# A change to a kernel

A Trainium2 kernel in raw Bass. Each change is traced through the code before it is run; then its result is given, and at the end why.

## The inputs

The reference program's inputs, by name, type and shape:

~~~text
x: float32 [4, 256, 256]
ctx_1024: float32 [4, 256, 128]
mask_BxS2_bf1: bool [4, 256]
L0_attn_ln_w: float32 [256]
L0_attn_ln_b: float32 [256]
L0_attn_W_in: float32 [256, 768]
L0_attn_W_out: float32 [256, 256]
L0_xattn_Wq: float32 [128, 128]
L0_xattn_bq: float32 [128]
L0_xattn_Wk: float32 [128, 128]
L0_xattn_bk: float32 [128]
L0_ffn_norm_w: float32 [256]
L0_ffn_gate_w: float32 [32, 256]
L0_ffn_w13: float32 [32, 256, 256]
L0_ffn_w2: float32 [32, 128, 256]
L0_ffn_shared_gate_w: float32 [256, 128]
L0_ffn_shared_up_w: float32 [256, 128]
L0_ffn_shared_down_w: float32 [128, 256]
L1_attn_norm_w: float32 [256]
L1_attn_in_proj_w: float32 [1024, 256]
L1_attn_conv_w: float32 [512, 1, 4]
L1_attn_conv_b: float32 [512]
L1_attn_x_proj_w: float32 [33, 512]
L1_attn_dt_w: float32 [512, 1]
L1_attn_dt_b: float32 [512]
L1_attn_A_log: float32 [512, 16]
L1_attn_D_param: float32 [512]
L1_attn_out_proj_w: float32 [256, 512]
L1_xattn_Wq: float32 [256, 2048]
L1_xattn_Wk: float32 [128, 1024]
L1_xattn_Wv: float32 [128, 1024]
L1_xattn_Wo: float32 [2048, 256]
L1_ffn_Wr: float32 [256, 8]
L1_ffn_Wg: float32 [8, 256, 176]
L1_ffn_Wu: float32 [8, 256, 176]
L1_ffn_Wd: float32 [8, 176, 256]
L1_ffn_Sg: float32 [256, 704]
L1_ffn_Su: float32 [256, 704]
L1_ffn_Sd: float32 [704, 256]
L1_ffn_Wsg: float32 [256, 1]
~~~

## The kernel

This version passes the check below. Parts that the changes do not touch are left out, as marked.

~~~python
from contextlib import ExitStack
import numpy as np
import concourse.bass as bass
from concourse import mybir
F32 = mybir.dt.float32
BF16 = mybir.dt.bfloat16
U32 = mybir.dt.uint32
U8 = mybir.dt.uint8
ALU = mybir.AluOpType
ACT = mybir.ActivationFunctionType
AX = mybir.AxisListType
EXP_LN = "natural_log_exp_and_others"
P = 128
B, S, D = 4, 256, 256
T = B * S
TILES = T // P
TPB = S // P
DB = D // P
C = 128
LN_EPS = 1e-5
H0, DH0 = 16, D // 16
E0, K0, I0 = 32, 4, 128
CAP = 2 * T * K0 // E0
ROT = DH0 // 2
DI, NST, KC = 512, 16, 4
IB = DI // P
HALF = 512
NHALF = T // HALF
BPH = HALF // S
# ... lines 30 to 46 left out
        for tt in range(TPB):
# ... lines 48 to 64 left out
UPB = HKV * TPB
# ... lines 66 to 69 left out
def side_work():
# ... lines 71 to 73 left out
    for b in range(B):
        u0 = b * UPB
        first = u0 - UPB + 2 if b else -1
# ... lines 77 to 90 left out
        self.engine, self.book, self.n = engine, book, 0
# ... lines 92 to 96 left out
def decoder(nc, ins, out, known):
    book = {}
    def at(*step):
        return known[step] if known is not None else 1
    ctx = ExitStack()
    with ctx:
        def sb(name, shape, dt=F32):
            return ctx.enter_context(nc.sbuf_tensor(name, shape, dt))
        def sem(name):
            return ctx.enter_context(nc.semaphore(name))
        X = sb("X", [P, TILES, D])
        XS = sb("XS", [P, 2 * TPB, D])
# ... lines 109 to 113 left out
        ident = sb("ident", [P, P])
# ... lines 115 to 117 left out
        iota32 = iota_e[:, :]
# ... lines 119 to 124 left out
                def take(shape, dt=F32):
                    n = int(np.prod(shape))
                    words = n if dt in (F32, U32) else -(-n // (2 if dt == BF16 else 4))
                    a = used[tag]
                    used[tag] += words
                    assert used[tag] <= size, (name, tag, used[tag])
                    v = whole[:, a:a + words]
                    if dt != F32:
                        v = v.bitcast(dt)
                    if len(shape) == 1:
                        return v
                    names = "abcd"[:len(shape)]
                    return v.rearrange(f"p ({' '.join(names)}) -> p {' '.join(names)}",
                                       **dict(zip(names, shape)))
# ... lines 139 to 141 left out
        take = ping("A")
# ... lines 143 to 156 left out
        cx = take([TILES, C])
        q0, k0 = take([T]), take([T])
        en = take([S])
        m0, s0 = take([TILES]), take([TILES])
        xTb = take([2, DB, S])
        XSb = take([TPB, D])
        take = pong("C")
        nwb = take([D])
# ... lines 165 to 170 stand in the diff
        tri, ones = take([P], BF16), take([P], BF16)
# ... lines 172 to 182 stand in the diff
        G = take([4, 2, D])
# ... lines 184 to 190 stand in the diff
        wip, wxp, wop = take([DB, 2 * DI]), take([IB, 33]), take([IB, D])
        cw, cb, dtw, dtb, dpar, alog, Aneg = (take([IB, KC]), take([IB]), take([IB]), take([IB]), take([IB]),
                                              take([IB, NST]), take([IB, NST]))
        selbc = take([2 * NST * P], BF16).rearrange("p (n m) -> p n m", m=P)
        xTd = take([DB, HALF])
        xi = take([IB, BPH, S + KC - 1])
# ... lines 197 to 206 left out
        take = pong("E")
# ... lines 208 to 221 left out
        take = ping("F")
# ... lines 223 to 228 left out
        take = pong("F")
        xTf = take([NHALF, DB, HALF])
        lg, pr, sp1, rp = take([TILES, E1 + 1]), take([TILES, E1]), take([TILES]), take([TILES])
        np8, tp8, ti8, tif = take([TILES]), take([TILES, 8]), take([TILES, 8], U32), take([TILES, 2])
        cc, c2 = take([TILES, E1 + 1]), take([TILES, E1])
        chb, cmb = take([E1 + 1 + 1], BF16), take([E1 + 1 + 1], BF16)
        c27 = take([TILES, 27])
# ... lines 236 to 239 left out
        PS = ctx.enter_context(nc.psum_tensor("PS", [P, 8, 512], F32))
        def bank(i, n=1):
            return PS[:, i:i + n, :]
        h_dram = nc.dram_tensor("h_dram", (T, D), F32, kind="Internal").ap()
        eo_dram = nc.dram_tensor("eo_dram", (E0 * CAP, D), F32, kind="Internal").ap()
        slots_dram = nc.dram_tensor("slots_dram", (E0 * CAP, 1), U32, kind="Internal").ap()
        pe_done, act_done = sem("pe_done"), sem("act_done")
        dve_done, pool_done = sem("dve_done"), sem("pool_done")
        PEs, ACs, VEs, POs = Steps("pe", book), Steps("act", book), Steps("dve", book), Steps("pool", book)
        x_in, ctx_in, attn_w_in, xattn_w_in = sem("x_in"), sem("ctx_in"), sem("attn_w_in"), sem("xattn_w_in")
        moe_w_in, const_in, mamba_w_in, xattn1_w_in = sem("moe_w_in"), sem("const_in"), sem("mamba_w_in"), sem("xattn1_w_in")
        ffn1_w_in = sem("ffn1_w_in")
        expert_in = [sem(f"expert_in{i}") for i in range(NW)]
        h_stored = [sem(f"h_stored{i}") for i in range(2 * TPB)]
# ... lines 254 to 260 stand in the diff
        block = ctx.enter_context(nc.Block())
        @block.sync
        def _(sp):
            xv = ins["x"].rearrange("b (t p) d -> p (b t) d", p=P)
            for b in range(B):
                sp.dma_start(X[:, TPB * b:TPB * b + TPB, :], xv[:, TPB * b:TPB * b + TPB, :]).then_inc(x_in, 16)
            sp.dma_start(cx, ins["ctx"].rearrange("b (t p) d -> p (b t) d", p=P)).then_inc(ctx_in, 16)
            sp.dma_start(ident[:, :], ins["ident"]).then_inc(const_in, 16)
# ... lines 269 to 275 left out
            sp.dma_start(iota32, ins["iota32"]).then_inc(const_in, 16)
            sp.dma_start(tri, ins["tri"]).then_inc(const_in, 16)
            sp.dma_start(tokid, ins["tokid"]).then_inc(const_in, 16)
            sp.dma_start(nwb, ins["norm_w"].partition_broadcast(P)).then_inc(const_in, 16)
            sp.dma_start(gw, ins["gate_wT"].rearrange("(k p) n -> p k n", p=P)).then_inc(moe_w_in, 16)
# ... lines 281 to 290 left out
            for t in range(TILES):
                sp.wait_ge(dve_done, at("dve", "C.h", t))
                sp.dma_start(h_dram[t * P:(t + 1) * P, :], XS[:, t % (2 * TPB), :]).then_inc(h_stored[t % 4], 16)
            sp.wait_ge(scattered, 16 * TILES * K0)
            sp.dma_start(tab[0:2 * E0, :], slots_dram.rearrange("(j p) o -> j (p o)", p=P)).then_inc(table_in, 16)
# ... lines 296 to 299 left out
            for dst, name in ((wxp, "x_projT"), (wop, "out_projT"), (cw, "conv_w"), (cb, "conv_b"), (dtw, "dt_w"),
# ... lines 301 to 304 left out
                sp.dma_start(dst, src).then_inc(mamba_w_in, 16)
# ... lines 306 to 314 left out
            for i in range(2):
                sp.wait_ge(eo_stored[i], 16 * E0 // 2)
# ... lines 317 to 332 left out
            for t in range(0, TILES, 4):
                sp.wait_ge(dve_done, at("dve", "F.x", t + 3))
                sp.dma_start(ov[:, t:t + 4, :], X[:, t:t + 4, :]).then_inc(out_stored, 16)
            sp.wait_ge(out_stored, 16 * 2)
        @block.gpsimd
        def _(pool):
            POs(nc.gpsimd.memset(zero1, 0).then_inc(pool_done, 1), "zeros")
            POs(nc.gpsimd.memset(Va, 0.0).then_inc(pool_done, 1), "A.V")
            POs(nc.gpsimd.memset(ones, 1.0).then_inc(pool_done, 1), "ones")
# ... lines 342 to 345 left out
                    for w, to, frm, n in ((0, 3, 0, 2), (0, 5, 0, 1), (1, 4, 0, 2), (1, 2, 0, 1)):
                        POs(nc.gpsimd.tensor_copy(st[:, w, :, to * DH0:(to + n) * DH0], st[:, w, :, frm * DH0:(frm + n) * DH0])
                            .then_inc(pool_done, 1), "A.stack", b, tt)
# ... lines 349 to 355 stand in the diff
                        in_=tokid[:, t:t + 1], in_offset=None,
                        bounds_check=E0 * CAP - 1, oob_is_err=False).then_inc(scattered, 16)
            for i in range(4):
                pool.wait_ge(h_stored[i], 16 * TILES // 4)
            pool.wait_ge(dve_done, at("dve", "C.slot_tok"))
            for j in range(2 * E0):
                if j >= 8:
                    pool.wait_ge(pe_done, at("pe", "C.xT", j // 2 - 4))
                nc.gpsimd.indirect_dma_start(
                    out=G[:, (j // 2) % 4, j % 2, :], out_offset=None, in_=h_dram,
                    in_offset=bass.IndirectOffsetOnAxis(ap=slot_tok[:, j:j + 1], axis=0),
                    bounds_check=T - 1, oob_is_err=False).then_inc(gathered[(j // 2) % 4], 16)
            pool.wait_ge(pe_done, at("pe", "B.end"))
            pool.wait_ge(dve_done, at("dve", "B.end"))
            pool.wait_ge(act_done, at("act", "B.end"))
            POs(nc.gpsimd.memset(xi[:, :, :, 0:KC - 1], 0.0).then_inc(pool_done, 1), "D.pad")
# ... lines 372 to 384 stand in the diff
                    POs(nc.gpsimd.memset(dA[:, r, :, 0:HALF:S], 0.0).then_inc(pool_done, 1), "D.zero", hf, r)
                for n in range(NST):
                    s = hf * NST + n
# ... lines 388 to 391 left out
                    POs(nc.gpsimd.tensor_tensor(
                        hbuf(s), dtu, bn.rearrange("p (o n) -> p o n", o=1).broadcast_to((P, IB, HALF)),
                        ALU.mult).then_inc(pool_done, 1), "D.Bu", s)
            book[("pool", "D.end")] = POs.n
        @block.scalar
        def _(act):
            a = nc.scalar
            def ln(name, b, second):
                act.wait_ge(dve_done, at("dve", name + ".mv", b))
                t0 = TPB * b
                var = mv[:, t0:t0 + TPB, 1]
                ACs(a.activation(lnv[:, 0, t0:t0 + TPB], var, ACT.Ln, bias=LN_EPS).then_inc(act_done, 1))
                if second:
                    ACs(a.activation(lnv[:, 1, t0:t0 + TPB], var, ACT.Ln, bias=LN_EPS * second, scale=1.0 + second).then_inc(act_done, 1))
                act.wait_ge(act_done, ACs.n)
                k = 2 if second else 1
                ACs(a.activation(rstd[:, 0:k, t0:t0 + TPB], lnv[:, 0:k, t0:t0 + TPB], ACT.Exp, scale=-0.5).then_inc(act_done, 1),
# ... lines 409 to 476 left out
                        ACs(a.activation(attT[:, t // 2, :, (t % 2) * P:(t % 2) * P + P],
                                         bank(6)[:, 0, 0:2 * P].rearrange("p (m n) -> p m n", m=2), ACT.Copy).then_inc(act_done, 1), "map", t)
            def rows_b(b):
# ... lines 480 to 486 stand in the diff
                if b + 1 < B:
                    rows_b(b + 1)
                    if b + 2 == B:
                        book[("act", "B.end")] = ACs.n
                ln("C", b, 1e-6)
                for t in range(TPB * b, TPB * b + TPB):
# ... lines 493 to 499 stand in the diff
                act.wait_ge(pe_done, at("pe", "C.sgu", hf))
                if hf:
                    act.wait_ge(dve_done, at("dve", "C.sact", hf - 1))
                ACs(a.activation(sgs, bank(4)[:, 0, :], ACT.Silu).then_inc(act_done, 1), "C.sgs", hf)
            for e in range(E0):
# ... lines 505 to 507 left out
                ACs(a.activation(sg[:, e % 2, :], bank(2 + e % 2)[:, 0, 0:CAP], ACT.Silu).then_inc(act_done, 1), "C.sg", e)
# ... lines 509 to 515 left out
            for b in range(BPH):
# ... lines 517 to 523 left out
            def d_inner(hf, m):
# ... lines 525 to 529 left out
                ACs(a.activation(xi[:, m, :, KC - 1:], src.rearrange("p (b s) -> p b s", b=BPH), ACT.Copy).then_inc(act_done, 1))
# ... lines 531 to 586 left out
            for i in range(-1, LAST_STEP + 1):
# ... lines 588 to 602 left out
                for kind, b, *w in side.get(i, []):
# ... lines 604 to 615 left out
                    elif kind == "queries":
# ... lines 617 to 620 left out
                        ACs(a.activation(QE[:, c % 3], bank(7)[:, 0, :].rearrange("p (h s) -> p h s", h=GR), ACT.Copy,
                                         scale=float(P) ** -0.5).then_inc(act_done, 1), "E.queries", b, w[0])
# ... lines 623 to 643 left out
        def _(dve):
            v = nc.vector
            def ln(name, b, second, residual):
                t0 = TPB * b
                for t in range(t0, t0 + TPB):
                    VEs(v.bn_stats(stats[:, t, :], X[:, t, :]).then_inc(dve_done, 1))
# ... lines 650 to 652 left out
            def ln_apply(name, b, second, residual, free, rows=XS):
                t0 = TPB * b
# ... lines 655 to 657 left out
                for t in range(t0, t0 + TPB):
                    VEs(v.tensor_scalar(rows[:, t % rows.shape[1], :], X[:, t, :], mv[:, t, 0:1], rstd[:, 1 if second else 0, t:t + 1],
                                        ALU.subtract, ALU.mult).then_inc(dve_done, 1), name + ".xs", b)
                if residual:
                    for t in range(t0, t0 + TPB):
                        VEs(v.tensor_scalar(XN[:, t % TPB, :], X[:, t, :], mv[:, t, 0:1], rstd[:, 0, t:t + 1],
                                            ALU.subtract, ALU.mult).then_inc(dve_done, 1))
                    dve.wait_ge(dve_done, VEs.n)
                    for t in range(t0, t0 + TPB):
                        VEs(v.tensor_tensor(X[:, t, :], X[:, t, :], XN[:, t % TPB, :], ALU.add).then_inc(dve_done, 1), name + ".res", b)
            def add_to_x(t, psum, *step):
                VEs(v.tensor_tensor(X[:, t, :], X[:, t, :], psum, ALU.add).then_inc(dve_done, 1), *step)
# ... lines 670 to 674 left out
            VEs(v.tensor_copy(identb, ident[:, :]).then_inc(dve_done, 1), "identb")
# ... lines 676 to 680 left out
            def pieces(b, tt):
# ... lines 682 to 686 left out
                VEs(v.tensor_tensor(t1, qk[:, :, :, 0:ROT], table(0, 0, ROT), ALU.mult).then_inc(dve_done, 1))
                VEs(v.tensor_tensor(t2[:, :, :, 0:ROT:2], qk[:, :, :, 1:ROT:2], table(1, 0, ROT // 2), ALU.mult).then_inc(dve_done, 1))
                VEs(v.tensor_tensor(t2[:, :, :, 1:ROT:2], qk[:, :, :, 0:ROT:2], table(1, 1, ROT // 2), ALU.mult).then_inc(dve_done, 1))
                VEs(v.tensor_scalar(R[:, 0, :, ROT:], qk[:, 0, :, ROT:], DH0 ** -0.5, None, ALU.mult).then_inc(dve_done, 1))
                VEs(v.tensor_copy(R[:, 1, :, ROT:], qk[:, 1, :, ROT:]).then_inc(dve_done, 1), "A.qk", b, tt)
                dve.wait_ge(dve_done, VEs.n)
                VEs(v.tensor_tensor(R[:, :, :, 0:ROT], t1, t2, ALU.add).then_inc(dve_done, 1))
# ... lines 694 to 707 left out
            for i in range(-1, LAST0 + 1):
# ... lines 709 to 718 left out
                if 0 <= n < UNITS0:
                    dve.wait_ge(act_done, at("act", "A.P", n))
                    VEs(v.reciprocal(ria[:, n % 3, :], rsa[:, n % 3, :]).then_inc(dve_done, 1))
                    dve.wait_ge(dve_done, VEs.n)
                    for j in range(2):
                        VEs(v.tensor_scalar(Pa[:, n % 3, j, :], Pa[:, n % 3, j, :], ria[:, n % 3, j:j + 1], None, ALU.mult)
# ... lines 725 to 731 left out
                for kind, t in maps.get(i, []):
                    if kind == "energy":
                        dve.wait_ge(pe_done, at("pe", "en", t))
                        VEs(v.tensor_reduce(m0[:, t:t + 1], bank(6)[:, 0, 0:S], AX.X, ALU.max, negate=True).then_inc(dve_done, 1), "m0", t)
                    elif kind == "scale":
                        dve.wait_ge(act_done, at("act", "en", t))
                        VEs(v.reciprocal(s0[:, t:t + 1], s0[:, t:t + 1]).then_inc(dve_done, 1))
                        dve.wait_ge(dve_done, VEs.n)
                        VEs(v.tensor_scalar(en, en, s0[:, t:t + 1], None, ALU.mult).then_inc(dve_done, 1), "enn", t)
            def rows_b(b):
                ln("B", b, False, False)
                def free():
                    if b:
                        dve.wait_ge(pe_done, at("pe", "B.xT", b - 1))
                ln_apply("B", b, False, False, free, rows=XSb)
            dve.wait_ge(dve_done, VEs.n)
            dve.wait_ge(const_in, 16 * N_CONST)
            rows_b(0)
            for b in range(B):
# ... lines 751 to 757 stand in the diff
                dve.wait_ge(dve_done, VEs.n)
                ln("C", b, True, True)
                def free(b=b):
                    if b < 2:
                        dve.wait_ge(pe_done, at("pe", "A.rows", B - 1))
                    else:
                        dve.wait_ge(pe_done, at("pe", "C.hT", TPB * (b - 2) + 1))
                        for i in range(TPB):
                            dve.wait_ge(h_stored[(TPB * b + i) % 4], 16)
# ... lines 767 to 804 stand in the diff
                if hf:
                    dve.wait_ge(pe_done, at("pe", "C.sout", hf - 1))
                VEs(v.tensor_tensor(acs, sgs, bank(5)[:, 0, :], ALU.mult).then_inc(dve_done, 1), "C.sact", hf)
# ... lines 808 to 811 left out
                if hf == 0:
                    dve.wait_ge(table_in, 16)
                    VEs(v.tensor_copy(tabf[0:2 * E0, :], tab[0:2 * E0, :]).then_inc(dve_done, 1), "C.tabf")
                    dve.wait_ge(pe_done, at("pe", "C.tabT"))
                    VEs(v.tensor_copy(slot_tok, bank(0)[:, 0, 0:2 * E0]).then_inc(dve_done, 1), "C.slot_tok")
            def gated(e):
# ... lines 818 to 820 left out
                VEs(v.tensor_tensor(ac[:, e % 2, :], sg[:, e % 2, :], bank(2 + e % 2)[:, 0, CAP:2 * CAP], ALU.mult).then_inc(dve_done, 1),
# ... lines 822 to 828 left out
            turned(1)
            for e in range(E0):
                gated(e)
# ... lines 832 to 840 stand in the diff
                def free():
                    if b < BPH:
                        dve.wait_ge(pe_done, at("pe", "C.hT", TILES - 1))
                        for i in range(4):
                            dve.wait_ge(h_stored[i], 16 * TILES // 4)
# ... lines 846 to 848 left out
            def conv(hf, m):
                dve.wait_ge(act_done, at("act", "D.xi", hf, m))
                um = us[:, hf, m, :].rearrange("p (b s) -> p b s", b=BPH)
                for k in range(KC - 1):
                    if k:
                        dve.wait_ge(dve_done, VEs.n)
                    VEs(v.scalar_tensor_tensor(out=um, in0=xi[:, m, :, k:k + S], scalar=cw[:, m, k:k + 1], in1=um,
                                               op0=ALU.mult, op1=ALU.add).then_inc(dve_done, 1), "D.conv", hf, m)
            dve.wait_ge(act_done, at("act", "D.A"))
            VEs(v.tensor_scalar(Aneg, Aneg, -1.0, None, ALU.mult).then_inc(dve_done, 1), "D.A")
            dve.wait_ge(mamba_w_in, 16 * N_MAMBA)
            VEs(v.tensor_copy(wdt, wxp[:, :, 32:33].broadcast_to((P, IB, P))).then_inc(dve_done, 1), "D.wdt")
            for b in range(BPH):
# ... lines 862 to 868 stand in the diff
                conv(0, m)
            book[("dve", "C.end")] = VEs.n
            for b in range(BPH, B):
                ln("D", b, True, True)
            for hf in range(NHALF):
# ... lines 874 to 890 left out
                for m in range(IB):
                    if hf and m == 0:
                        dve.wait_ge(act_done, at("act", "D.dA", hf * NST - 1))
                    VEs(v.tensor_scalar(dt[:, m, :], bank(6)[:, 0, :], dtw[:, m:m + 1], dtb[:, m:m + 1], ALU.mult, ALU.add).then_inc(dve_done, 1), "D.v", hf, m)
                for m in range(IB):
                    dve.wait_ge(act_done, at("act", "D.sp", hf, m))
                    VEs(v.scalar_tensor_tensor(out=dt[:, m, :], in0=dt[:, m, :], scalar=0.0, in1=e1[:, m, :], op0=ALU.max, op1=ALU.add).then_inc(dve_done, 1))
                    dve.wait_ge(dve_done, VEs.n)
                    VEs(v.tensor_tensor(dtu[:, m, :], dt[:, m, :], u[:, m, :], ALU.mult).then_inc(dve_done, 1), "D.dtu", hf, m)
# ... lines 900 to 903 left out
                for n in range(NST):
# ... lines 905 to 908 left out
                    VEs(v.tensor_tensor_scan(h.rearrange(flat), dA[:, s % 2].rearrange(flat), h.rearrange(flat), 0.0,
                                             ALU.mult, ALU.add).then_inc(dve_done, 1), "D.scan", s)
                    dve.wait_ge(dve_done, VEs.n)
                    dve.wait_ge(pe_done, at("pe", "D.C", s))
                    VEs(v.tensor_tensor(h, h, bank(4 + s % 2).broadcast_to((P, IB, HALF)), ALU.mult).then_inc(dve_done, 1), "D.hC", s)
# ... lines 914 to 916 left out
                def skip(m):
                    dve.wait_ge(pe_done, at("pe", "D.y", hf, m))
                    VEs(v.scalar_tensor_tensor(out=u[:, m, :], in0=u[:, m, :], scalar=dpar[:, m:m + 1], in1=bank(m)[:, 0, :],
                                               op0=ALU.mult, op1=ALU.add).then_inc(dve_done, 1), "D.yu", hf, m)
                def gate(m):
                    dve.wait_ge(dve_done, at("dve", "D.yu", hf, m))
                    dve.wait_ge(act_done, at("act", "D.sz", hf, m))
                    VEs(v.tensor_tensor(sz[:, m, :], sz[:, m, :], u[:, m, :], ALU.mult).then_inc(dve_done, 1), "D.yz", hf, m)
# ... lines 925 to 937 left out
            VEs(v.tensor_scalar(mrowb[0:1, :], mrow[0:1].rearrange("p b s -> p (b s)"), 1.0, -NEG, ALU.subtract, ALU.mult).then_inc(dve_done, 1), "E.mrow")
            VEs(v.tensor_reduce(mflag, vfl, AX.X, ALU.max).then_inc(dve_done, 1))
# ... lines 940 to 949 left out
            for i in range(-1, LAST_STEP + 1):
# ... lines 951 to 960 left out
                if 0 <= n < UNITS:
                    b = unit(n)[0]
                    dve.wait_ge(act_done, at("act", "E.P", n))
                    VEs(v.reciprocal(rie[:, n % 3, :], rse[:, n % 3, :]).then_inc(dve_done, 1))
                    dve.wait_ge(dve_done, VEs.n)
                    for j in range(GR):
                        VEs(v.tensor_scalar(Pe[:, n % 3, j, :], Pe[:, n % 3, j, :], rie[:, n % 3, j:j + 1], mflag[:, b:b + 1],
                                            ALU.mult, ALU.mult).then_inc(dve_done, 1), "E.Pn", n)
# ... lines 969 to 992 left out
            for t in range(TILES):
                dve.wait_ge(pe_done, at("pe", "F.logits", t))
                VEs(v.tensor_copy(lg[:, t, :], bank(2 + t % 2)[:, 0, 0:E1 + 1]).then_inc(dve_done, 1), "F.lg", t)
                dve.wait_ge(dve_done, VEs.n)
                VEs(v.tensor_reduce(np8[:, t:t + 1], lg[:, t, 0:E1], AX.X, ALU.max, negate=True).then_inc(dve_done, 1), "F.max", t)
                dve.wait_ge(act_done, at("act", "F.pr", t))
                VEs(v.reciprocal(rp[:, t:t + 1], sp1[:, t:t + 1]).then_inc(dve_done, 1))
                VEs(v.tensor_scalar(cc[:, t, E1:], lg[:, t, E1:], 1.0, None, ALU.add).then_inc(dve_done, 1))
                dve.wait_ge(dve_done, VEs.n)
                VEs(v.tensor_scalar(pr[:, t, :], pr[:, t, :], rp[:, t:t + 1], None, ALU.mult).then_inc(dve_done, 1))
# ... lines 1003 to 1010 left out
                VEs(v.tensor_scalar(cc[:, t, 0:E1], iota8, tif[:, t, 0:1], tp8[:, t, 0:1], ALU.is_equal, ALU.mult).then_inc(dve_done, 1))
                VEs(v.tensor_scalar(c2[:, t, :], iota8, tif[:, t, 1:2], tp8[:, t, 1:2], ALU.is_equal, ALU.mult).then_inc(dve_done, 1))
                dve.wait_ge(dve_done, VEs.n)
                VEs(v.tensor_tensor(cc[:, t, 0:E1], cc[:, t, 0:E1], c2[:, t, :], ALU.add).then_inc(dve_done, 1))
# ... lines 1015 to 1026 left out
            for hf in range(NHALF):
                for f in range(FB):
# ... lines 1029 to 1031 left out
                    VEs(v.tensor_tensor(tf[0:m, n % 2, :], sgf[0:m, n % 2, :], bank(2 + n % 2)[0:m, 0, :], ALU.mult).then_inc(dve_done, 1))
# ... lines 1033 to 1035 left out
                    VEs(v.tensor_tensor(acf[0:m, n % 3, :], tf[0:m, n % 2, :], bank(4 + n % 2)[0:m, 0, :], ALU.mult).then_inc(dve_done, 1), "F.act", n)
# ... lines 1037 to 1040 left out
        def _(pe):
            te = nc.tensor
            def mm(dst, lhsT, rhs, start=True, stop=True, **kw):
                return te.matmul(dst, lhsT, rhs, start=start, stop=stop, **kw)
# ... lines 1045 to 1060 left out
            for i in range(-1, LAST0 + 1):
# ... lines 1062 to 1093 left out
                for kind, b, *w in side.get(i, []):
# ... lines 1095 to 1103 left out
                    elif kind == "turn":
# ... lines 1105 to 1107 left out
                        for h in range(8):
                            last = te.transpose(pb[:, h * P:h * P + P], stack[:, tt, qk, 8 * half + h, :], identb)
                    else:
                        pe.wait_ge(act_done, at("act", "A.cT", TPB * b + w[0]))
                        for g in range(4):
                            last = mm(bank(7)[:, 0, 0:D], CTa[:, g, :], w_out[:, g, :], g == 0, g == 3)
                    PEs(last.then_inc(pe_done, 1), "A." + kind, b, *w)
                for kind, t in maps.get(i, []):
                    if kind == "context":
                        emptied(6, ("act", "context", t))
                        for j in range(4):
                            last = te.transpose(bank(6)[:, 0, j * P:j * P + P], cx[:, 4 * t + j, :], ident[:, :])
                        PEs(last.then_inc(pe_done, 1), "context", t)
                    elif kind == "qk":
                        emptied(6, ("act", "map.qk", t))
                        PEs(mm(bank(6)[:, 0, :], (wq0, wk0)[t // 2], ctxT[:, 512 * (t % 2):512 * (t % 2) + 512]).then_inc(pe_done, 1), "map.qk", t)
                    elif kind == "energy":
                        emptied(6, ("act", "en", t))
                        b = t // 2
                        PEs(mm(bank(6)[:, 0, 0:S], q0[:, t * P:t * P + P], k0[:, b * S:b * S + S]).then_inc(pe_done, 1), "en", t)
                    elif kind == "turn":
                        emptied(6, ("act", "map", t))
                        pe.wait_ge(dve_done, at("dve", "enn", t))
                        for m in range(2):
                            last = te.transpose(bank(6)[:, 0, m * P:m * P + P], en[:, m * P:m * P + P], ident[:, :])
                        PEs(last.then_inc(pe_done, 1), "map", t)
            def rows_b(b):
                if b:
                    pe.wait_ge(act_done, at("act", "B.xT", b - 1))
                transposes(bank(6)[:, 0, :].rearrange("p (k n) -> p k n", k=DB), "B", b, ("B.xT", b), rows=XSb)
                pe.wait_ge(act_done, at("act", "B.xT", b))
                if b:
                    pe.wait_ge(dve_done, at("dve", "B.x", b - 1, 1))
# ... lines 1141 to 1175 stand in the diff
                for w in range(2):
                    for k in range(DB):
                        last = mm(bank(4 + w)[:, 0, :], sgu[:, k, w * I0:w * I0 + I0], hT[:, k, hf * HALF:hf * HALF + HALF], k == 0, k == DB - 1)
                PEs(last.then_inc(pe_done, 1), "C.sgu", hf)
                pe.wait_ge(dve_done, at("dve", "C.sact", hf))
                for tt in range(HALF // P):
                    last = mm(bank(6 + tt // 2)[:, 0, (tt % 2) * D:(tt % 2) * D + D], acs[:, tt * P:tt * P + P], sdn)
                PEs(last.then_inc(pe_done, 1), "C.sout", hf)
                if hf == 0:
                    pe.wait_ge(dve_done, at("dve", "C.tabf"))
                    PEs(te.transpose(bank(0)[:, 0, 0:2 * E0], tabf[0:2 * E0, :], ident[0:2 * E0, 0:2 * E0]).then_inc(pe_done, 1), "C.tabT")
            def expert_rows(e):
# ... lines 1188 to 1190 left out
                for s in range(2):
                    for k in range(DB):
                        last = te.transpose(bank(e % 2)[:, 0, k * CAP + s * P:k * CAP + s * P + P], G[:, e % 4, s, k * P:k * P + P], ident[:, :])
                PEs(last.then_inc(pe_done, 1), "C.xT", e)
            def expert_up(e):
# ... lines 1196 to 1199 left out
                for w in range(2):
                    for k in range(DB):
                        last = mm(bank(2 + e % 2)[:, 0, w * CAP:w * CAP + CAP], w13[:, e % NW, k, w * I0:w * I0 + I0], XTc[:, e % 2, k, :],
# ... lines 1203 to 1221 left out
            pe.wait_ge(act_done, at("act", "C.eo", E0 - 1))
# ... lines 1223 to 1230 left out
            def product_in(dst, m, *step):
                for k in range(DB):
                    last = mm(dst, wip[:, k, m * P:m * P + P], xTd[:, k, :], k == 0, k == DB - 1)
# ... lines 1234 to 1240 left out
            for hf in range(NHALF):
                for m in range(IB):
                    pe.wait_ge(act_done, at("act", "D.u", hf, m))
                    mm(bank(7)[0:33, 0, :], wxp[:, m, :], us[:, hf, m, :], m == 0, m == IB - 1)
                    last = mm(bank(6)[:, 0, :], wdt[:, m, :], us[:, hf, m, :], m == 0, m == IB - 1)
# ... lines 1246 to 1254 left out
                def spread_b(s):
                    if s % NST and s < end:
                        pe.wait_ge(act_done, at("act", "D.Bb", s - 1))
                    if s < end:
                        PEs(mm(bank(6)[:, 0, :], selbc[0:96, s % NST, :], xs3[0:96, :]).then_inc(pe_done, 1), "D.B", s)
                def spread_c(s):
                    if s < end:
                        PEs(mm(bank(4 + s % 2)[:, 0, :], selbc[0:96, NST + s % NST, :], xs3[0:96, :]).then_inc(pe_done, 1), "D.C", s)
                first = hf * NST
# ... lines 1264 to 1271 stand in the diff
                        pe.wait_ge(act_done, at("act", "D.sz", hf, IB - 1))
                    for m in range(IB):
                        last = mm(bank(m)[:, 0, :], ident[:, :], hbuf(s)[:, m, :], s == first, s == end - 1)
# ... lines 1275 to 1291 left out
                for m in range(IB):
                    pe.wait_ge(dve_done, at("dve", "D.yz", hf, m))
                    for tt in range(HALF // P):
                        last = mm(bank(4 + tt // 2)[:, 0, (tt % 2) * D:(tt % 2) * D + D], sz[:, m, tt * P:tt * P + P], wop[:, m, :],
# ... lines 1296 to 1303 left out
            def item(kind, b, w=()):
# ... lines 1305 to 1314 left out
                elif kind == "values":
                    o = b * S + (w[0] // 2) * P
                    PEs(mm(bank(7)[:, 0, :], ctxT[:, o:o + P], wv1[:, (w[0] % 2) * 512:(w[0] % 2) * 512 + 512]).then_inc(pe_done, 1), *step)
# ... lines 1318 to 1330 left out
            for i in range(-1, LAST_STEP + 1):
                if 0 <= i < UNITS:
# ... lines 1333 to 1338 left out
                    dst = bank(i % 3)[:, 0, :]
# ... lines 1340 to 1376 left out
            def weights_turned(t):
# ... lines 1378 to 1380 left out
                PEs(te.transpose(bank(4 + t % 2)[0:27, 0, 0:P], c27[:, t, :], ident[:, :]).then_inc(pe_done, 1), "F.cT", t)
            for t in range(TILES):
# ... lines 1383 to 1388 left out
                PEs(last.then_inc(pe_done, 1), "F.logits", t)
# ... lines 1390 to 1392 left out
            pe.wait_ge(act_done, at("act", "F.cT", TILES - 1))
            def up(n):
# ... lines 1395 to 1401 left out
                PEs(mm(bank(4 + n % 2)[0:m, 0, :], sel27[0:27, f * P:f * P + m], cT[0:27, hf * HALF:hf * HALF + HALF]).then_inc(pe_done, 1), "F.gu", n)
# ... lines 1403 to 1416 left out
def kernel(**inputs):
# ... lines 1418 to 1435 left out
    tri = (np.arange(P)[:, None] < np.arange(P)[None, :]).astype(bf)
# ... lines 1437 to 1472 left out
~~~

## The check

Each version is built for the chip and then run in the instruction-level simulator with its race detector on. The run must end, and the outputs must be finite and agree with the reference within bounds. A version can fail by a data race, a semaphore race, a deadlock, NaN or inf, wrong values, a read of memory that it has not written, or a refusal by the build. The simulator fills memory that was never written with NaN and refuses most reads of bytes that still belong to an earlier tile. The race detector takes semaphore waits and drains, with what follows from them, as order. Queue order serves between TensorE's matmuls and transposes, except in the row-tile case below; on another engine it does not order a compute instruction's write after an earlier compute instruction's read, whatever the distance. It also counts as data races, when nothing orders them, two engines on one PSUM bank and 32-partition quadrant, reads included; two matmuls from different row tiles of one tiling mode into one bank and quadrant; and two Pool instructions in which different Q7 cores both read or both write the same 16 partitions, the cores being counted from each operand's start partition. A wait on an engine's compute instruction covers its earlier compute instructions. Most reads of SBUF or PSUM bytes last written under another tensor's name are refused, padding included.

## Change 1, to the kernel above

~~~diff
--- before.py
+++ after.py
@@ -165,6 +165,7 @@
         gw = take([DB, E0])
         sgu, sdn = take([DB, 2 * I0]), take([D])
         NW = 6
+        NY = 4
         w13, w2 = take([NW, DB, 2 * I0]), take([NW, D])
         hT = take([DB, T])
         tokid = take([TILES], U32)
@@ -172,11 +173,11 @@
         top8, idx8 = take([TILES, 8]), take([TILES, 8], U32)
         negm, ex4, sm4 = take([TILES]), take([TILES, K0]), take([TILES])
         w4 = take([TILES, K0])
-        idf = take([K0])
-        oh, ohp = take([K0, E0]), take([K0, E0])
+        idf = take([TPB * K0])
+        oh, ohp = take([TPB, K0, E0]), take([TPB, K0, E0])
         sel_tile = take([TILES, E0], BF16)
-        posk, over, base = take([K0]), take([K0]), take([K0])
-        rowf, slotf = take([K0]), take([K0])
+        posk, over, base = take([TPB * K0]), take([TPB * K0]), take([TPB * K0])
+        rowf, slotf = take([TPB * K0]), take([TPB * K0])
         row, slot = take([TILES, K0], U32), take([TILES, K0], U32)
         tab, tabf = take([P], U32), take([P])
         slot_tok = take([2 * E0], U32)
@@ -184,7 +185,7 @@
         XTc = take([2, DB, CAP])
         sg, ac = take([2, CAP]), take([2, CAP])
         EO = take([2, 2, D])
-        Y = take([2, K0, D])
+        Y = take([NY, K0, D])
         sgs, acs = take([HALF]), take([HALF])
         zero1 = take([64], U32)
         take = ping("D")
@@ -254,7 +255,7 @@
         table_clear, scattered, table_in = sem("table_clear"), sem("scattered"), sem("table_in")
         gathered = [sem(f"gathered{i}") for i in range(4)]
         eo_stored = [sem(f"eo_stored{i}") for i in range(2)]
-        y_in = [sem(f"y_in{i}") for i in range(2)]
+        y_in = [sem(f"y_in{i}") for i in range(NY)]
         out_stored = sem("out_stored")
         N_X, N_CONST, N_ATTN, N_XATTN, N_MOE, N_MAMBA, N_XATTN1, N_FFN1 = 4, 7, 2, 3, 4, 10, 6, 5
         ahead = mamba_ahead()
@@ -349,7 +350,7 @@
             pool.wait_ge(table_clear, 16)
             pool.wait_ge(const_in, 16 * N_CONST)
             for t in range(TILES):
-                pool.wait_ge(dve_done, at("dve", "C.slot", t))
+                pool.wait_ge(dve_done, at("dve", "C.slot", t // TPB))
                 for k in range(K0):
                     nc.gpsimd.indirect_dma_start(
                         out=slots_dram, out_offset=bass.IndirectOffsetOnAxis(ap=slot[:, t, k:k + 1], axis=0),
@@ -372,13 +373,13 @@
             for i in range(2):
                 pool.wait_ge(eo_stored[i], 16 * E0 // 2)
             for t in range(TILES):
-                if t >= 2:
-                    pool.wait_ge(dve_done, at("dve", "C.comb", t - 2))
+                if t >= NY:
+                    pool.wait_ge(dve_done, at("dve", "C.comb", t - NY))
                 for k in range(K0):
                     nc.gpsimd.indirect_dma_start(
-                        out=Y[:, t % 2, k, :], out_offset=None, in_=eo_dram,
+                        out=Y[:, t % NY, k, :], out_offset=None, in_=eo_dram,
                         in_offset=bass.IndirectOffsetOnAxis(ap=row[:, t, k:k + 1], axis=0),
-                        bounds_check=E0 * CAP - 1, oob_is_err=False).then_inc(y_in[t % 2], 16)
+                        bounds_check=E0 * CAP - 1, oob_is_err=False).then_inc(y_in[t % NY], 16)
             for hf in range(NHALF):
                 pool.wait_ge(dve_done, at("dve", "D.dtu", hf, IB - 1))
                 for r in range(2):
@@ -480,7 +481,7 @@
                 ln("B", b, None)
                 act.wait_ge(pe_done, at("pe", "B.xT", b))
                 if b >= 2:
-                    act.wait_ge(pe_done, at("pe", "B.out", b - 2))
+                    act.wait_ge(pe_done, at("pe", "B.out", b - 2, 1))
                 ACs(a.activation(xTb[:, b % 2], bank(6)[:, 0, :].rearrange("p (k n) -> p k n", k=DB), ACT.Copy).then_inc(act_done, 1), "B.xT", b)
             rows_b(0)
             for b in range(B):
@@ -493,7 +494,8 @@
                     act.wait_ge(pe_done, at("pe", "C.hT", t))
                     ACs(a.activation(hT[:, :, t * P:t * P + P], bank(t % 2)[:, 0, 0:2 * P].rearrange("p (k n) -> p k n", k=DB),
                                      ACT.Copy).then_inc(act_done, 1), "C.hT", t)
-                    act.wait_ge(dve_done, at("dve", "C.top", t))
+                act.wait_ge(dve_done, at("dve", "C.top", b))
+                for t in range(TPB * b, TPB * b + TPB):
                     ACs(a.activation(ex4[:, t, :], top8[:, t, 0:K0], ACT.Exp, bias=negm[:, t:t + 1],
                                      accum_out=sm4[:, t:t + 1]).then_inc(act_done, 1), "C.ex4", t)
             for hf in range(NHALF):
@@ -751,7 +753,7 @@
                 if b + 1 < B:
                     rows_b(b + 1)
                 for tt in range(TPB):
-                    dve.wait_ge(pe_done, at("pe", "B.out", b))
+                    dve.wait_ge(pe_done, at("pe", "B.out", b, TPB - 1))
                     add_to_x(TPB * b + tt, bank(7)[:, 0, tt * D:tt * D + D], "B.x", b, tt)
                 if b == B - 1:
                     book[("dve", "B.end")] = VEs.n
@@ -767,38 +769,42 @@
                 ln_apply("C", b, True, True, free)
                 for t in range(TPB * b, TPB * b + TPB):
                     VEs(v.tensor_tensor(XS[:, t % 4, :], XS[:, t % 4, :], nwb, ALU.mult).then_inc(dve_done, 1), "C.h", t)
-                for t in range(TPB * b, TPB * b + TPB):
+                t0, tend = TPB * b, TPB * b + TPB
+                for t in range(t0, tend):
                     dve.wait_ge(pe_done, at("pe", "C.logits", t))
-                    L = bank(2 + t % 2)[:, 0, 0:E0]
-                    VEs(v.max(top8[:, t, :], L).then_inc(dve_done, 1))
-                    dve.wait_ge(dve_done, VEs.n)
-                    VEs(v.max_index(idx8[:, t, :], top8[:, t, :], L).then_inc(dve_done, 1))
-                    VEs(v.tensor_scalar(negm[:, t:t + 1], top8[:, t, 0:1], -1.0, None, ALU.mult).then_inc(dve_done, 1), "C.top", t)
-                    dve.wait_ge(dve_done, VEs.n)
-                    VEs(v.tensor_copy(idf, idx8[:, t, 0:K0]).then_inc(dve_done, 1))
-                    dve.wait_ge(dve_done, VEs.n)
-                    VEs(v.tensor_tensor(oh, iota32.rearrange("p (o e) -> p o e", o=1).broadcast_to((P, K0, E0)),
-                                        idf.rearrange("p (k o) -> p k o", o=1).broadcast_to((P, K0, E0)), ALU.is_equal).then_inc(dve_done, 1))
-                    VEs(v.tensor_scalar(base, idf, float(CAP), None, ALU.mult).then_inc(dve_done, 1))
-                    dve.wait_ge(dve_done, VEs.n)
-                    with nc.allow_low_precision(reason="0 and 1"):
-                        VEs(v.tensor_reduce(sel_tile[:, t, :], oh.rearrange("p k e -> p e k"), AX.X, ALU.add).then_inc(dve_done, 1), "C.sel", t)
-                    dve.wait_ge(pe_done, at("pe", "C.pos", t))
-                    VEs(v.tensor_tensor(ohp, oh, bank(4 + t % 2)[:, 0, 0:E0].rearrange("p (o e) -> p o e", o=1).broadcast_to((P, K0, E0)),
-                                        ALU.mult).then_inc(dve_done, 1), "C.ohp", t)
-                    dve.wait_ge(dve_done, VEs.n)
-                    VEs(v.tensor_reduce(posk, ohp, AX.X, ALU.add).then_inc(dve_done, 1))
-                    dve.wait_ge(dve_done, VEs.n)
-                    VEs(v.tensor_scalar(over, posk, float(CAP - 1), float(E0 * CAP), ALU.is_gt, ALU.mult).then_inc(dve_done, 1))
-                    VEs(v.scalar_tensor_tensor(out=rowf, in0=posk, scalar=float(CAP - 1), in1=base, op0=ALU.min, op1=ALU.add).then_inc(dve_done, 1))
-                    dve.wait_ge(dve_done, VEs.n)
-                    VEs(v.tensor_tensor(slotf, rowf, over, ALU.add).then_inc(dve_done, 1))
-                    VEs(v.tensor_copy(row[:, t, :], rowf).then_inc(dve_done, 1))
-                    dve.wait_ge(dve_done, VEs.n)
-                    VEs(v.tensor_copy(slot[:, t, :], slotf).then_inc(dve_done, 1), "C.slot", t)
-                    dve.wait_ge(act_done, at("act", "C.ex4", t))
-                    VEs(v.reciprocal(sm4[:, t:t + 1], sm4[:, t:t + 1]).then_inc(dve_done, 1))
-                    dve.wait_ge(dve_done, VEs.n)
+                    VEs(v.max(top8[:, t, :], bank(2 + t % 2)[:, 0, 0:E0]).then_inc(dve_done, 1))
+                dve.wait_ge(dve_done, VEs.n)
+                for t in range(t0, tend):
+                    VEs(v.max_index(idx8[:, t, :], top8[:, t, :], bank(2 + t % 2)[:, 0, 0:E0]).then_inc(dve_done, 1))
+                VEs(v.tensor_scalar(negm[:, t0:tend].rearrange("p (t o) -> p t o", o=1), top8[:, t0:tend, 0:1], -1.0, None, ALU.mult)
+                    .then_inc(dve_done, 1), "C.top", b)
+                dve.wait_ge(dve_done, VEs.n)
+                VEs(v.tensor_copy(idf.rearrange("p (t k) -> p t k", t=TPB), idx8[:, t0:tend, 0:K0]).then_inc(dve_done, 1))
+                dve.wait_ge(dve_done, VEs.n)
+                VEs(v.tensor_tensor(oh.rearrange("p t k e -> p (t k) e"), iota32.rearrange("p (o e) -> p o e", o=1).broadcast_to((P, TPB * K0, E0)),
+                                    idf.rearrange("p (k o) -> p k o", o=1).broadcast_to((P, TPB * K0, E0)), ALU.is_equal).then_inc(dve_done, 1))
+                VEs(v.tensor_scalar(base, idf, float(CAP), None, ALU.mult).then_inc(dve_done, 1))
+                dve.wait_ge(dve_done, VEs.n)
+                with nc.allow_low_precision(reason="0 and 1"):
+                    VEs(v.tensor_reduce(sel_tile[:, t0:tend, :], oh.rearrange("p t k e -> p t e k"), AX.X, ALU.add).then_inc(dve_done, 1), "C.sel", b)
+                dve.wait_ge(pe_done, at("pe", "C.pos", b))
+                for tt in range(TPB):
+                    VEs(v.tensor_tensor(ohp[:, tt], oh[:, tt], bank(4 + b % 2)[:, 0, tt * E0:tt * E0 + E0].rearrange("p (o e) -> p o e", o=1)
+                                        .broadcast_to((P, K0, E0)), ALU.mult).then_inc(dve_done, 1), "C.ohp", b)
+                dve.wait_ge(dve_done, VEs.n)
+                VEs(v.tensor_reduce(posk, ohp.rearrange("p t k e -> p (t k) e"), AX.X, ALU.add).then_inc(dve_done, 1))
+                dve.wait_ge(dve_done, VEs.n)
+                VEs(v.tensor_scalar(over, posk, float(CAP - 1), float(E0 * CAP), ALU.is_gt, ALU.mult).then_inc(dve_done, 1))
+                VEs(v.scalar_tensor_tensor(out=rowf, in0=posk, scalar=float(CAP - 1), in1=base, op0=ALU.min, op1=ALU.add).then_inc(dve_done, 1))
+                dve.wait_ge(dve_done, VEs.n)
+                VEs(v.tensor_tensor(slotf, rowf, over, ALU.add).then_inc(dve_done, 1))
+                VEs(v.tensor_copy(row[:, t0:tend, :], rowf.rearrange("p (t k) -> p t k", t=TPB)).then_inc(dve_done, 1))
+                dve.wait_ge(dve_done, VEs.n)
+                VEs(v.tensor_copy(slot[:, t0:tend, :], slotf.rearrange("p (t k) -> p t k", t=TPB)).then_inc(dve_done, 1), "C.slot", b)
+                dve.wait_ge(act_done, at("act", "C.ex4", tend - 1))
+                VEs(v.reciprocal(sm4[:, t0:tend], sm4[:, t0:tend]).then_inc(dve_done, 1))
+                dve.wait_ge(dve_done, VEs.n)
+                for t in range(t0, tend):
                     VEs(v.tensor_scalar(w4[:, t, :], ex4[:, t, :], sm4[:, t:t + 1], None, ALU.mult).then_inc(dve_done, 1), "C.w4", t)
             for hf in range(NHALF):
                 dve.wait_ge(act_done, at("act", "C.sgs", hf))
@@ -832,9 +838,9 @@
                 if e + 2 < E0:
                     turned(e + 2)
             def combine(t):
-                dve.wait_ge(y_in[t % 2], 16 * K0 * (t // 2 + 1))
+                dve.wait_ge(y_in[t % NY], 16 * K0 * (t // NY + 1))
                 for k in range(K0):
-                    VEs(v.scalar_tensor_tensor(out=X[:, t, :], in0=Y[:, t % 2, k, :], scalar=w4[:, t, k:k + 1], in1=X[:, t, :],
+                    VEs(v.scalar_tensor_tensor(out=X[:, t, :], in0=Y[:, t % NY, k, :], scalar=w4[:, t, k:k + 1], in1=X[:, t, :],
                                                op0=ALU.mult, op1=ALU.add).then_inc(dve_done, 1), "C.comb", t)
                     dve.wait_ge(dve_done, VEs.n)
             def rows_d(b):
@@ -862,7 +868,6 @@
                 for t in range(TPB * b, TPB * b + TPB):
                     combine(t)
                 ln("D", b, True, True)
-            for b in range(BPH):
                 rows_d(b)
             for m in range(IB):
                 combine(HALF // P + m)
@@ -1141,35 +1146,41 @@
                 for tt in range(TPB):
                     for k in range(DB):
                         last = mm(bank(7)[:, 0, tt * D:tt * D + D], xTb[:, b % 2, k, tt * P:tt * P + P], attT[:, b, k, :], k == 0, k == DB - 1)
-                PEs(last.then_inc(pe_done, 1), "B.out", b)
+                    PEs(last.then_inc(pe_done, 1), "B.out", b, tt)
             pe.wait_ge(act_done, at("act", "map", TILES - 1))
             pe.wait_ge(moe_w_in, 16 * N_MOE)
             pe.wait_ge(pool_done, at("pool", "ones"))
             rows_b(0)
-            for t in range(TILES):
-                if t % TPB == 0 and t // TPB + 1 < B:
-                    rows_b(t // TPB + 1)
-                    if t // TPB + 2 == B:
+            for b in range(B):
+                if b + 1 < B:
+                    rows_b(b + 1)
+                    if b + 2 == B:
                         book[("pe", "B.end")] = PEs.n
-                pe.wait_ge(dve_done, at("dve", "C.h", t))
-                if t >= 2:
-                    pe.wait_ge(act_done, at("act", "C.hT", t - 2))
-                for k in range(DB):
-                    last = te.transpose(bank(t % 2)[:, 0, k * P:k * P + P], XS[:, t % 4, k * P:k * P + P], ident[:, :])
-                PEs(last.then_inc(pe_done, 1), "C.hT", t)
-                pe.wait_ge(act_done, at("act", "C.hT", t))
-                if t >= 2:
-                    pe.wait_ge(dve_done, at("dve", "C.top", t - 2))
-                for k in range(DB):
-                    last = mm(bank(2 + t % 2)[:, 0, 0:E0], hT[:, k, t * P:t * P + P], gw[:, k, :], k == 0, k == DB - 1)
-                PEs(last.then_inc(pe_done, 1), "C.logits", t)
-                pe.wait_ge(dve_done, at("dve", "C.sel", t))
-                if t >= 2:
-                    pe.wait_ge(dve_done, at("dve", "C.ohp", t - 2))
-                for i in range(t):
-                    mm(bank(4 + t % 2)[:, 0, 0:E0], ones, sel_tile[:, i, :], i == 0, False)
-                PEs(mm(bank(4 + t % 2)[:, 0, 0:E0], tri, sel_tile[:, t, :], t == 0, True).then_inc(pe_done, 1), "C.pos", t)
-            pe.wait_ge(dve_done, at("dve", "C.slot", TILES - 1))
+                for t in range(TPB * b, TPB * b + TPB):
+                    pe.wait_ge(dve_done, at("dve", "C.h", t))
+                    if b:
+                        pe.wait_ge(act_done, at("act", "C.hT", t - 2))
+                    for k in range(DB):
+                        last = te.transpose(bank(t % 2)[:, 0, k * P:k * P + P], XS[:, t % 4, k * P:k * P + P], ident[:, :])
+                    PEs(last.then_inc(pe_done, 1), "C.hT", t)
+                for t in range(TPB * b, TPB * b + TPB):
+                    pe.wait_ge(act_done, at("act", "C.hT", t))
+                    if b:
+                        pe.wait_ge(dve_done, at("dve", "C.top", b - 1))
+                    for k in range(DB):
+                        last = mm(bank(2 + t % 2)[:, 0, 0:E0], hT[:, k, t * P:t * P + P], gw[:, k, :], k == 0, k == DB - 1)
+                    PEs(last.then_inc(pe_done, 1), "C.logits", t)
+                pe.wait_ge(dve_done, at("dve", "C.sel", b))
+                if b >= 2:
+                    pe.wait_ge(dve_done, at("dve", "C.ohp", b - 2))
+                for tt in range(TPB):
+                    t = TPB * b + tt
+                    dst = bank(4 + b % 2)[:, 0, tt * E0:tt * E0 + E0]
+                    for i in range(t):
+                        mm(dst, ones, sel_tile[:, i, :], i == 0, False)
+                    last = mm(dst, tri, sel_tile[:, t, :], t == 0, True)
+                PEs(last.then_inc(pe_done, 1), "C.pos", b)
+            pe.wait_ge(dve_done, at("dve", "C.slot", B - 1))
             for hf in range(NHALF):
                 if hf:
                     pe.wait_ge(dve_done, at("dve", "C.xs", hf - 1))
@@ -1264,8 +1275,9 @@
                 for i in range(2):
                     spread_b(first + i)
                     spread_c(first + i)
+                spread_b(first + 2)
                 for s in range(first, end):
-                    spread_b(s + 2)
+                    spread_b(s + 3)
                     pe.wait_ge(dve_done, at("dve", "D.hC", s))
                     spread_c(s + 2)
                     if s == first:
~~~

### Trace

1. The hunks, in order.
- `NY = 4`. `idf`, `posk`, `over`, `base`, `rowf`, `slotf` go from 4 to 8 words; `oh`, `ohp` become `[2, 4, 32]`. `Y` goes from 2 to 4 slots, and `y_in` from 2 to 4 semaphores.
- Pool scatter waits for `C.slot` at `t // TPB`. Pool gather into `Y` uses `t % NY`.
- ACT waits `B.out` with key `(b-2, 1)`. `C.ex4` is moved into a second loop behind `C.top` of b.
- DVE waits `B.out` `(b, TPB-1)`. Routing is done per batch (two tiles) with banks 2, 3 for logits and 4+b%2 for positions.
- `combine` uses `t % NY`. `rows_d(b)` joins the loop of `ln("D", b, ...)`.
- PE: `B.out` per tt; routing transposes, logits and positions per batch.
- PE: `spread_b` in bank 6 runs one step further ahead.

2. Space in pong "C": the growth is 8 KiB for `Y`, 1 KiB for `oh` and `ohp`, 96 bytes for the small ones. In words the tag adds up: weights, `nwb` and `hT` 7744; the tiles from `tokid` to `slot_tok` 1416; `G` 2048; `XTc`, `sg`/`ac`, `EO` 1024 each; `Y` 4096; `sgs`/`acs` 1024; `zero1` 64. That is 19464 words, about 76 KiB per partition. The size of the pong region and of several other tags is left out, so no total against the limit can be formed; 76 KiB alone is far below the roughly 208 KiB usable. `sgs`, `acs` and `zero1` move, but each is written by its own instruction before use.

3. Do the wider `Y` slots race? Gather t = 0..3 goes to slots 0..3 without a wait, all unused before. Gather t = 4 waits `C.comb` 0, which is the last of four increments of `combine(0)`, assuming the book keeps the last step of a name. `combine(0)` waits `y_in[0] >= 64`; four DMAs of 16 give 64. `combine(4)` waits 16*4*2 = 128, and the second four are issued only after `combine(0)` has passed its wait. So the full count belongs to the right slot, and no increment of t = 4 can fill the count of t = 0. For t = 7: slot 3, Pool wait on `C.comb` 3, DVE wait 128. `row[:, t, :]` is written before `C.slot`, on which Pool waited earlier. Closed.

4. `B.out` by tt: bank 7 holds columns 0..255 for tt = 0 and 256..511 for tt = 1. PE increments after each. If DVE read after tt = 0 only, PE would be writing the same bank; the line `dve.wait_ge(pe_done, at("pe", "B.out", b, TPB - 1))` waits for both. ACT reuses `xTb[:, b % 2]` after `B.out` (b-2, 1), thus after both tiles have read it. PE's next write to bank 7 keeps its wait on `B.x` (b-1, 1). No printed line still uses the short key.

5. PE routing, transposes. b = 0: t = 0 into bank 0, t = 1 into bank 1, no wait, as nothing precedes in these banks in this loop. b = 1: t = 2 waits ACT `C.hT` 0, t = 3 waits `C.hT` 1. ACT reads bank 0 while PE writes bank 1, which are different banks. XS slots are t % 4; DVE at b >= 2 waits `C.hT` of 2(b-2)+1 and the stores, so slots 0, 1 are free at b = 2. b = 3 likewise uses 2, 3 after `C.hT` 3.

6. Logits. t = 0 in bank 2, t = 1 in bank 3, after ACT `C.hT` t. At b = 1 PE waits `C.top` 0. DVE issues max(0), max(1), a wait, max_index(0), max_index(1), then the `negm` instruction named `C.top`. The wait on it covers the reads of both banks. Does max on bank 2 meet a PE write? PE may be writing bank 3, another bank. Closed.

7. Positions. Both tiles use bank 4+b%2 in columns 0..31 and 32..63. Suspicion: does the start of the second group spoil the first? By the Trainium skill's PSUM page `first_mm` clears the written bits of the whole bank but not the data. The tt = 0 group has issued its last matmul before tt = 1 starts, and TensorE matmuls complete in program order, so the finished sums stay. For b = 0: t = 0 is only `tri` with start; t = 1 is `ones` on tile 0 with start, then `tri`. For b = 3, t = 7: seven `ones` then `tri`, start at i = 0. `sel_tile` for tiles 0..t is written at `C.sel` b or before. DVE reads after `C.pos` b, taken on the last matmul. Bank 4 is rewritten at b = 2 after `C.ohp` 0, whose name stands on both tt instructions; the last covers both. `C.sgu` writes banks 4 and 5 after `C.slot` B-1, which follows all reads.

8. DVE buffers now shared over a batch; write after read needs a wait. `idf` is read by `oh` and `base`, then a wait follows. `oh` is read by the reduce and `ohp`, then a wait. `ohp` is read by the `posk` reduce, then a wait. `posk` is read by `over` and `rowf`, then a wait. `over` is read by `slotf` and `rowf` by `slotf` and the `row` copy, then a wait. `slotf` is read by the `slot` copy, and the wait after the reciprocal covers it. `base` is read by `rowf`, covered too. Read after write is also behind a wait at each step: top8 before max_index, idx8 before the copy, sm4 before `w4`. Closed.

9. Shapes. `oh` as `p (t k) e` is [P, 8, 32]; `iota32` and `idf` are broadcast to the same. The `sel_tile` reduce takes [P, 2, 32, 4] with steps 128, 1, 32 and writes [P, 2, 32]; it stays under `allow_low_precision`. Three free dims stand in the rotary `tensor_tensor` already, so such patterns are expressible; a limit for the reduce is not stated by the Trainium skill. The `ohp` products are per tt, [P, 4, 32] each, one PSUM input. `negm` is [P, 2, 1] on both sides. The sum over k is still taken per tile, so values match the old code.

10. Cycle among engines in stage C? At b: DVE `rows_b(b+1)`, `B.x` b, ln C, `C.h`, then waits logits. ACT: `rows_b(b+1)`, ln C, hT for both, then `C.top` b, then ex4. PE: `rows_b(b+1)`, both transposes, both logits, `C.sel`, positions. Logits need ACT hT and, from b = 1, `C.top` b-1; `C.top` needs logits; `C.sel` follows; `C.pos`; then DVE waits ex4 of tend-1, which needs `C.top`. No back edge, since ACT no longer interposes ex4(t) before hT(t+1).

11. `rows_d(b)` inside the loop. DVE: combine 0, 1, ln D 0, `rows_d(0)`, combine 2, 3, ln D 1, `rows_d(1)`. `rows_d(0)` needs ACT's ln D 0, which needs `D.mv` 0 only. ACT's body (517 to 523) is left out; whether it does the ln pair first or alternates, ln D 0 comes before ln D 1 in any ordinary batch order. `rows_d(0)` writes XS and X of tiles 0, 1; combine(2) touches X tile 2, so no overlap. The XN reuse in `rows_d(1)` is preceded by the `dve.wait_ge(dve_done, VEs.n)` in each combine, which orders it after the reads.

12. `spread_b`, one further. Start: B(0), C(0), B(1), C(1), B(2); B(1) waits `D.Bb` 0, B(2) waits `D.Bb` 1. At s = 0: B(3) waits `D.Bb` 2, before `D.hC` 0. Can `D.Bb` 2 depend on something PE issues later? At worst it needs Pool's `D.Bu` of an earlier step and `dA` slots freed by `D.scan` 0; scan needs no later PE work, and `D.hC` 0 and 1 need C(0), C(1), already issued. A middle trip s = 7: B(10) waits `D.Bb` 9; `hbuf` of step 8 or 9 could need the product of 6 or earlier, issued. That holds if the ring, left out, has at least three buffers. The last trips, s = 13..15, ask for 16..18: `s < end` makes them empty before any lookup. Bank 6 is still protected by the wait on the previous `D.Bb`. The ACT body is left out, so this remains the least certain point.

13. Weighing: no race, bank conflict or count error was found on printed lines. The remaining doubts are the hidden ACT order behind `D.Bb` and the unseen region size. The riskiest new access is the two position groups in one bank, closed by the group order on PE and by `C.pos` on the last matmul. The forecast is a pass.

Verdict before the run: it passes the check (chance of passing: 84 in 100).

### Result

The version passed the check.

## Why change 1 passed

A near version failed with a data race:

~~~text
PsumBankConflict: PSUM bank conflict (core 0): DVE READ(PS) and the earlier PE WRITE(PS) both use PSUM bank 7, partitions 0-31, and nothing orders them: the earlier instruction is PE instruction #1020 and engine DVE is only synchronized with PE instructions through #1018.
Prior Instruction I-7295 :  PE Matmult out=[dt.float32@PS_set+3840:[[4096, 128], [1, 256]]] in=[dt.float32@attT_set+256:[[2048, 128], [1, 256]], dt.float32@ping_set+25124:[[26430, 128], [1, 128]]] start_tensor_calc=False stop_tensor_calc=True tile_size=(128, 128) tile_position=(0, 0)  update:S[pe_done]++1
[cut]
~~~

From that version to this one:

~~~diff
--- before.py
+++ after.py
@@ -754,5 +754,5 @@
                     rows_b(b + 1)
                 for tt in range(TPB):
-                    dve.wait_ge(pe_done, at("pe", "B.out", b, tt))
+                    dve.wait_ge(pe_done, at("pe", "B.out", b, TPB - 1))
                     add_to_x(TPB * b + tt, bank(7)[:, 0, tt * D:tt * D + D], "B.x", b, tt)
                 if b == B - 1:
~~~

The change could most easily have broken at bank 7. PE now increments once per tile: `PEs(last.then_inc(pe_done, 1), "B.out", b, tt)`. Both tiles lie in that bank, columns 0 to 255 and 256 to 511, on the same partitions. DVE stays safe because each read first waits `dve.wait_ge(pe_done, at("pe", "B.out", b, TPB - 1))`, so it starts only when the second tile's last matmul is complete.

The near version waited with `tt` instead, and that is its only differing line. Its DVE read of tile 0 could then run while PE wrote tile 1. The message shows this: the PE write at `PS_set+3840` is 7 × 512 + 256, tile 1's columns, with `stop_tensor_calc=True`. That is #1020, and DVE was synchronized only through #1018, two matmuls back, which fits tile 0's second matmul (DB = 2).

The deciding rule stands in the message and in the Trainium skill's PSUM page: two engines must not be on one bank and 32-partition quadrant at once, even at disjoint columns. Before the change the single increment came after both tiles, so its one wait covered the whole bank. Neither version was run on a chip.

The trace in hindsight. The forecast was right. Step 4 decided it: it named the wait on `TPB - 1` and said what reading after the first tile alone would meet, which is the near version's fault. Recounted against the code: 19464 words, `y_in` values 64 and 128, seven `ones` matmuls at t = 7, empty `spread_b` at 16 to 18. Step 11 assumed an ordinary order in left-out ACT lines, and step 12 guessed at the buffer rings behind `D.Bb`. The pass settles, for the simulator and build only, those two doubts, the unseen region size and the reduce's three free dimensions.

To carry over. When one increment for a PSUM bank is split into one per tile, check that a reader on another engine still waits for the last write to that bank and quadrant, not just for the columns it reads.
